# A change to a kernel

A Trainium2 kernel in raw Bass. Each change is traced through the code before it is run; then its result is given, and at the end why.

## The inputs

The reference program's inputs, by name, type and shape:

~~~text
x: float32 [32, 100, 256]
ctx_768: float32 [32, 361, 192]
L0_attn_mu_x: float32 [256]
L0_attn_W_x1: float32 [160, 256]
L0_attn_W_x2: float32 [256, 160]
L0_attn_x_bias: float32 [5, 256]
L0_attn_W_r: float32 [128, 256]
L0_attn_W_k: float32 [128, 256]
L0_attn_W_v: float32 [256, 256]
L0_attn_W_g: float32 [256, 256]
L0_attn_A_w: float32 [64, 256]
L0_attn_B_w: float32 [128, 64]
L0_attn_b_w: float32 [128]
L0_attn_bonus: float32 [4, 32]
L0_attn_gn_weight: float32 [256]
L0_attn_gn_bias: float32 [256]
L0_attn_W_o: float32 [256, 256]
L0_xattn_Wq: float32 [256, 256]
L0_xattn_bq: float32 [256]
L0_xattn_Wk: float32 [192, 256]
L0_xattn_bk: float32 [256]
L0_xattn_Wv: float32 [192, 256]
L0_xattn_bv: float32 [256]
L0_xattn_Wo: float32 [256, 256]
L0_xattn_bo: float32 [256]
L0_ffn_Wr: float32 [8, 256]
L0_ffn_W1: float32 [8, 1024, 256]
L0_ffn_W2: float32 [8, 256, 512]
~~~

## The kernel

This version passes the check below. Parts that the changes do not touch are left out, as marked.

~~~python
from contextlib import ExitStack
import concourse.bass as bass
from concourse import mybir
ALU = mybir.AluOpType
ACT = mybir.ActivationFunctionType
AX = mybir.AxisListType
F32 = mybir.dt.float32
BF16 = mybir.dt.bfloat16
U8 = mybir.dt.uint8
U32 = mybir.dt.uint32
I32 = mybir.dt.int32
BATCH, T, D = 32, 100, 256
EPS = 1e-5
G = 4
GROUPS = BATCH // G
GT = G * T
CC = D // 128
# ... lines 18 to 27 left out
E = 8
# ... lines 29 to 31 left out
TILES = (2 * BATCH * T + E * 127) // 128
ZERO_DMAS = 3
assert TILES % ZERO_DMAS == 0 and E % 2 == 0
def after(eng, semaphore, count):
    if not isinstance(count, int) or count > 0:
        eng.wait_ge(semaphore, count)
def stage_mixer(nc, w, x, x1, zeros, blank, slot_rows, zeroed):
    with ExitStack() as ctx:
        def sb(name, shape, dt=F32):
            return ctx.enter_context(nc.sbuf_tensor(name, shape, dt))
        def sem(name):
            return ctx.enter_context(nc.semaphore(name))
# ... lines 44 to 60 left out
        ident = sb("ident", [T, T])
        power = sb("power", [T, 16])
        eps = sb("eps", [T, 16])
        stats = sb("stats", [T, G, 6])
        mean_var = sb("mean_var", [T, G, 2])
        rstd = sb("rstd", [T, G])
        xn = sb("xn", [T, G, D])
        xn_t = sb("xn_t", [128, CC, G, T + 1])
# ... lines 69 to 90 left out
        bank_f = [ctx.enter_context(nc.psum_tensor(f"bank_f{i}", [128, 512], F32)) for i in range(4)]
        bank_l = [ctx.enter_context(nc.psum_tensor(f"bank_l{i}", [128, 512], F32)) for i in range(2)]
        bank_t = [ctx.enter_context(nc.psum_tensor(f"bank_t{i}", [128, 512], F32)) for i in range(2)]
        x_loaded = sem("x_loaded")
        w_loaded = sem("w_loaded")
        consts = sem("consts")
        waited = sem("waited")
        stats_done = sem("stats_done")
        mv_done = sem("mv_done")
        eps_added = sem("eps_added")
        rstd_done = sem("rstd_done")
        xn_done = sem("xn_done")
# ... lines 103 to 117 left out
        q_done = sem("q_done")
# ... lines 119 to 189 left out
        def _(pool):
# ... lines 191 to 232 left out
            def body(g, p, more):
                first = isinstance(g, int) and g == 0
# ... lines 235 to 259 left out
        def _(act):
# ... lines 261 to 264 left out
            def front(g, p, piece):
# ... lines 266 to 303 left out
                if piece == 7:
                    for i in range(2):
                        act.wait_ge(g_summed, g * 2 + i + 1)
                        after(act, gate_done, 2 * g)
                        src = bank_f[i][0:T].rearrange("p (b d) -> p b d", b=2)
                        act.activation(tanh_g[:, 2 * i:2 * i + 2], src, ACT.Tanh, scale=0.5).then_inc(tanh_done, 1)
                        act.activation(half_g[:, 2 * i:2 * i + 2], src, ACT.Copy, scale=0.5).then_inc(gate_in, 1)
            def heads(g, p, lv):
# ... lines 312 to 316 left out
                for h in range(3):
                    rows = slice(RK * h, RK * h + RK)
                    if lv == 0:
                        src, dst = q[rows, p, :, 0:T], q_heads[rows, 0, h]
                    else:
                        src = odd(q[rows, p], lv)
# ... lines 323 to 329 left out
            def turned(g):
# ... lines 331 to 333 left out
            def body(g, p, more):
                first = isinstance(g, int) and g == 0
# ... lines 336 to 347 left out
        def _(dve):
# ... lines 349 to 371 left out
            def norm_apply(g):
                dve.wait_ge(rstd_done, g + 1)
                after(dve, xn_turned, g * CC)
                for j in range(G):
                    dve.tensor_scalar(xn[:, j], rows_of(g, j, 1), mean_var[:, j, 0:1], rstd[:, j:j + 1],
                                      ALU.subtract, ALU.mult).then_inc(xn_done, 1)
            def front(g, p, piece):
                if piece == 1:
                    dve.wait_ge(xn_t_done, (g + 1) * CC)
                    dve.tensor_tensor(delta[:].rearrange("p c b t -> p (c b) t"),
                                      xn_t[:, :, :, 0:T].rearrange("p c b t -> p (c b) t"),
                                      xn_t[:, :, :, 1:T + 1].rearrange("p c b t -> p (c b) t"),
                                      ALU.subtract).then_inc(delta_done, 1)
                    dve.wait_ge(delta_done, g + 1)
                    for c in range(CC):
                        dve.scalar_tensor_tensor(xz[:, c], delta[:, c], mu_x[:, c:c + 1],
                                                 xn_t[:, c, :, 1:T + 1], ALU.mult, ALU.add).then_inc(xz_done, 1)
# ... lines 389 to 393 left out
                if piece == 7:
                    for i in range(2):
# ... lines 396 to 398 left out
                        dve.scalar_tensor_tensor(gate[:, p, 2 * i:2 * i + 2], tanh_g[:, 2 * i:2 * i + 2], 1.0,
                                                 half_g[:, 2 * i:2 * i + 2], ALU.add,
                                                 ALU.mult).then_inc(gate_done, 1)
            def heads(g, p, lv):
                rows = slice(RK * 3, RK * 4)
                if lv == 0:
                    dve.wait_ge(q_done, g + 1)
# ... lines 406 to 408 left out
                if lv == 0:
                    dve.tensor_scalar(q_heads[rows, 0, 3], q[rows, p, :, 0:T], bonus[rows, 0:1], None,
                                      ALU.mult).then_inc(heads_dve, 1)
                else:
                    src = odd(q[rows, p], lv)
                    dst = q_heads[rows, lv % 2, 3, :, 0:COLS[lv]].rearrange("p b (s h) -> p b s h", s=src.shape[2])
                    dve.tensor_copy(dst, src).then_inc(heads_dve, 1)
# ... lines 416 to 423 left out
            def decay_q(g, p, lv):
# ... lines 425 to 432 left out
                dve.tensor_tensor(qv[:, :, 1], qv[:, :, 1], tv[:, :, 0:1].to_broadcast([128, nseg, half]),
                                  ALU.mult).then_inc(q_decayed, 1)
                after(dve, k_decayed, g * (LEVELS - 2) + lv - 2)
                dve.tensor_tensor(total[:, (lv + 1) % 2, 0:nseg], tv[:, :, 0], tv[:, :, 1],
                                  ALU.mult).then_inc(total_done, 1)
            def decay_k(g, p, lv):
                half, nseg, qv, kv, tv = seg_views(p, lv)
                dve.wait_ge(level_summed, (g * LEVELS + lv) * G)
                dve.tensor_tensor(kv[:, :, 0], kv[:, :, 0], tv[:, :, 1:2].to_broadcast([128, nseg, half]),
                                  ALU.mult).then_inc(k_decayed, 1)
            def collect(g, lv):
                if lv == 0:
                    for j in range(G):
                        dve.wait_ge(level_summed, g * LEVELS * G + j + 1)
                        after(dve, o_summed, 2 * g)
                        dve.sem_inc(waited, 1)
# ... lines 449 to 452 left out
                for i in range(2):
                    dve.wait_ge(level_summed, (g * LEVELS + lv) * G + 2 * i + 2)
                    cols = COLS[lv]
                    src = bank_l[i][0:T, 0:8 * cols].rearrange("p (n c) -> p n c", n=8)
                    dst = attn[:, 2 * i:2 * i + 2].rearrange("p b h t -> p (b h) t")
                    if lv == LEVELS - 1:
                        dve.tensor_copy(dst[0:64, :, 64:T], src[0:64]).then_inc(attn_done, 1)
                    elif lv == LEVELS - 2:
                        dve.tensor_copy(dst[0:32, :, 32:64], src[0:32, :, 0:32]).then_inc(attn_done, 1)
                        dve.tensor_copy(dst[64:96, :, 96:T], src[64:96, :, 32:36]).then_inc(attn_done, 1)
                    else:
# ... lines 464 to 467 left out
                        dve.sem_inc(waited, 1)
                        dve.copy_predicated(to[:, :, :, 1], mask.unsqueeze(1).to_broadcast([T, 8, nseg, half]),
                                            src.rearrange("p n (s h) -> p n s h", h=half)).then_inc(attn_done, 1)
            def head_stats(g):
# ... lines 472 to 476 left out
                dve.sem_inc(waited, 1)
                for n in range(G * RH):
                    dve.bn_aggr(gn_mv[:, n], gn_stats[:, n]).then_inc(gn_mv_done, 1)
            def head_scale(g):
                dve.wait_ge(gn_mv_done, (g + 1) * G * RH)
                after(dve, o_turned, 2 * g)
                for i in range(2):
                    out = normed[:, 2 * i:2 * i + 2].rearrange("p b (h v) -> p (b h) v", h=RH)
                    dve.tensor_tensor(out, bank_t[i][0:T].rearrange("p (n v) -> p n v", v=RV),
                                      gn_mv[:, 8 * i:8 * i + 8, 0:1].to_broadcast([T, 8, RV]),
                                      ALU.subtract).then_inc(centred, 1)
                dve.wait_ge(gn_rstd_done, g + 1)
                for i in range(2):
                    out = normed[:, 2 * i:2 * i + 2].rearrange("p b (h v) -> p (b h) v", h=RH)
                    dve.wait_ge(centred, g * 2 + i + 1)
                    dve.tensor_tensor(out, out, gn_rstd[:, 8 * i:8 * i + 8].unsqueeze(2).to_broadcast([T, 8, RV]),
                                      ALU.mult).then_inc(scaled, 1)
            def residual(g):
                for i in range(2):
                    dve.wait_ge(out_summed, g * 2 + i + 1)
                    res = rows_of(g, 2 * i, 2)
                    dve.tensor_tensor(res, res, bank_t[i][0:T], ALU.add).then_inc(x1_done, 1)
# ... lines 499 to 505 left out
            def body(g, p, more):
                first = isinstance(g, int) and g == 0
# ... lines 508 to 536 left out
        def _(pe):
            pe.wait_ge(w_loaded, 16 * len(WEIGHTS))
            pe.wait_ge(consts, CONSTS)
# ... lines 540 to 549 left out
            def front(g, piece):
# ... lines 551 to 557 left out
                if piece == 0:
                    after(pe, gate_in, 2 * g)
                    pe.wait_ge(xn_done, (g + 1) * G)
# ... lines 561 to 584 left out
                if piece == 4:
                    mixed_ready(1)
                    project(bank_f[3], w_a, 1, a_summed)
                    pe.wait_ge(q_done, g + 1)
# ... lines 589 to 662 left out
            def body(g, p, more):
                first = isinstance(g, int) and g == 0
# ... lines 665 to 668 left out
                for s in range(LEVELS):
                    level(g, p, s)
                    if s == 6 and not first:
                        turn_out(g - 1)
                    if s == 7 and not first:
                        project_out(g - 1)
                    if more and s > 0:
# ... lines 676 to 680 left out
def every_batch(eng, body):
    for b in (0, 1):
        body(b, b, True, True)
    with eng.Fori(1, BATCH // 2 - 1) as i:
        for p in range(2):
# ... lines 686 to 692 stand in the diff
        def sem(name):
            return ctx.enter_context(nc.semaphore(name))
        w_q = sb("xw_q", [128, CC, D])
# ... lines 696 to 699 left out
        b_k = sb("xb_k", [128, CC])
        b_v = sb("xb_v", [128, D])
        b_o = sb("xb_o", [T, D])
        ident = sb("xident", [128, 128])
        ident_b = sb("xident_b", [T, T], BF16)
# ... lines 705 to 710 stand in the diff
        mean_var = sb("xmean_var", [T, 2])
        rstd = sb("xrstd", [T, 1])
        xn = sb("xxn", [T, D])
        xn_t = sb("xxn_t", [128, CC, T])
# ... lines 715 to 725 left out
        neg_diag = sb("neg_diag", [T, 2, 4, T], BF16)
        prob = sb("prob", [128, 2, 3, 4 * T])
        r_den = sb("r_den", [T, NH])
# ... lines 729 to 734 stand in the diff
        bank_o = ctx.enter_context(nc.psum_tensor("bank_o", [128, NH, 17], F32))
        bank_m = ctx.enter_context(nc.psum_tensor("bank_m", [128, 512], F32))
        names = ("w_loaded consts waited sp_waited kv_loaded stats_done mv_done eps_added rstd_done xn_done "
                 "xn_turned xn_t_done q_summed q_done q_high q_rest q_mid q_low q_stacked "
# ... lines 739 to 754 stand in the diff
        @block.sync
        def _(sp):
            def until(semaphore, count):
                if not isinstance(count, int) or count > 0:
                    sp.wait_ge(semaphore, count)
                    sp.sem_inc(sp_waited, 1)
            def load(b, p):
                until(kv_loaded, 16 * b)
                until(v_done, 3 * (b - 1))
                sp.dma_start(kv[:, p], w["ctx_t"][bass.ds(b, 1)].rearrange("o (c p) n -> p (o c) n", c=2)
                             ).then_inc(kv_loaded, 16)
            def stack(b, p):
                def spread(dst, part, slots, parts, c, done):
                    for slot in slots:
                        row = 16 * slot + 8 * c
                        sp.dma_start(dst[row:row + 8, p], part[:, parts, c]).then_inc(done, 16)
# ... lines 771 to 788 left out
            for tile, src in WEIGHTS:
                sp.dma_start(tile[:], src).then_inc(w_loaded, 16)
# ... lines 791 to 793 left out
            def body(b, p, more, more2):
# ... lines 795 to 798 left out
                if isinstance(b, int) and b < 2:
                    for e in range(b * E // 2, (b + 1) * E // 2):
                        sp.dma_start(w1[:, e], w["w1"][:, e]).then_inc(w1_loaded, 16)
            every_batch(sp, body)
        @block.gpsimd
        def _(pool):
            pool.memset(power[:], -0.5).then_inc(consts, 1)
            pool.memset(eps[:], EPS).then_inc(consts, 1)
            pool.memset(ones_b[:], 1.0).then_inc(consts, 1)
            pool.memset(val[:], 0.0).then_inc(consts, 1)
            pool.wait_ge(w_loaded, 16 * len(WEIGHTS))
            pool.wait_ge(consts, 4)
            pool.memset(val[:, :, :, :, 16:17], 1.0).then_inc(consts, 1)
            pool.tensor_copy(ident_b[:], ident[0:T, 0:T]).then_inc(consts, 1)
            pool.tensor_scalar(b_q4[:], b_q[:], 0.25, None, ALU.mult).then_inc(consts, 1)
            pool.wait_ge(consts, CONSTS)
            def norm(b):
                pool.wait_ge(mv_done, b + 1)
# ... lines 817 to 822 stand in the diff
                after(pool, k_stacked, STACKED * b)
                pool.tensor_tensor(kr[:, c], kf[:, c], k_part[:, 0, c], ALU.subtract).then_inc(k_rest, 1)
                pool.tensor_tensor(k_part[:, 1, c], kf[:, c], k_part[:, 0, c], ALU.subtract).then_inc(k_mid, 1)
                pool.wait_ge(k_rest, n)
                pool.wait_ge(k_mid, n)
                pool.tensor_tensor(k_part[:, 2, c], kr[:, c], k_part[:, 1, c], ALU.subtract).then_inc(k_low, 1)
            def split_q(b):
                pool.wait_ge(q_high, b + 1)
                after(pool, q_stacked, STACKED * b)
                pool.tensor_tensor(qr[:], qf[:], q_part[:, 0], ALU.subtract).then_inc(q_rest, 1)
                pool.tensor_tensor(q_part[:, 1], qf[:], q_part[:, 0], ALU.subtract).then_inc(q_mid, 1)
                pool.wait_ge(q_rest, b + 1)
                pool.wait_ge(q_mid, b + 1)
                pool.tensor_tensor(q_part[:, 2], qr[:], q_part[:, 1], ALU.subtract).then_inc(q_low, 1)
            def diag(b, t):
# ... lines 838 to 840 left out
                pool.tensor_tensor(neg_diag[:, t % 2], ident_b[:].unsqueeze(1).to_broadcast([T, 4, T]),
                                   neg_max[:, 4 * t:4 * t + 4].unsqueeze(2).to_broadcast([T, 4, T]),
                                   ALU.mult).then_inc(diag_done, 1)
# ... lines 844 to 850 left out
            def body(b, p, more, more2):
                if more:
# ... lines 853 to 857 left out
                after(pool, x_done, b - 1)
                pool.tensor_tensor(resid[:, p], x1[:, b, :] if isinstance(b, int) else
                                   x1[:, bass.ds(b, 1), :].rearrange("p o d -> p (o d)"), b_o[:],
# ... lines 861 to 871 stand in the diff
            def keys(b, c):
                n = CC * b + c + 1
                act.wait_ge(k_summed, n)
                after(act, k_low, n - CC)
                act.activation(kf[:, c], bank_m[:, 0:S], ACT.Identity, bias=b_k[:, c:c + 1]).then_inc(k_done, 1)
            def keys_high(b, c):
# ... lines 878 to 880 left out
                act.activation(k_part[:, 0, c], kf[:, c], ACT.Copy).then_inc(k_high, 1)
            def turned(b):
                act.wait_ge(xn_turned, b + 1)
                act.activation(xn_t[:], bank_m[:, 0:CC * T].rearrange("p (c t) -> p c t", c=CC),
                               ACT.Copy).then_inc(xn_t_done, 1)
            def queries(b):
                act.wait_ge(q_summed, b + 1)
                after(act, q_low, b)
                for c in range(CC):
                    act.activation(qf[:, c], bank_m[:, c * T:(c + 1) * T], ACT.Identity, bias=b_q4[:, c:c + 1],
                                   scale=0.25).then_inc(q_done, 1)
                act.wait_ge(q_done, CC * (b + 1))
                after(act, q_stacked, STACKED * b)
                act.activation(q_part[:, 0], qf[:], ACT.Copy).then_inc(q_high, 1)
# ... lines 895 to 898 left out
                    act.activation(prob[0:KEYS[c], t % 2, c], bank_st[c][0:KEYS[c], 0:4 * T],
                                   ACT.Exp).then_inc(exp_done, 1)
            def heads_turn(b):
# ... lines 902 to 907 stand in the diff
                keys_high(b, 0)
                keys(b, 1)
                keys_high(b, 1)
                queries(b)
            def body(b, p, more, more2):
                first = isinstance(b, int) and b == 0
                for t in range(4):
                    if more2 and t >= 2:
# ... lines 916 to 921 stand in the diff
                    if more2 and t == 3:
                        queries(b + 2)
                    if more2 and t >= 2:
# ... lines 925 to 930 stand in the diff
            def row(b):
                return x1[:, b, :] if isinstance(b, int) else x1[:, bass.ds(b, 1), :].rearrange("p o d -> p (o d)")
            def moments(b):
                dve.bn_stats(stats[:], row(b)).then_inc(stats_done, 1)
                dve.wait_ge(stats_done, b + 1)
                dve.sem_inc(waited, 1)
                dve.bn_aggr(mean_var[:], stats[:]).then_inc(mv_done, 1)
            def norm(b):
                dve.wait_ge(rstd_done, b + 1)
                dve.tensor_scalar(xn[:], row(b), mean_var[:, 0:1], rstd[:, 0:1], ALU.subtract,
                                  ALU.mult).then_inc(xn_done, 1)
            def values(b, p, c):
                dve.wait_ge(v_summed, 3 * b + max(c + 1, 2))
                dve.tensor_tensor(val[0:KEYS[c], p, c, :, 0:16],
                                  bank_v[0:KEYS[c], (c % 2) * D:(c % 2 + 1) * D].rearrange("p (h d) -> p h d", d=16),
                                  b_v[0:KEYS[c], :].rearrange("p (h d) -> p h d", d=16),
                                  ALU.add).then_inc(v_done, 1)
# ... lines 948 to 960 left out
            def normalise(b):
                dve.wait_ge(pv_summed, 4 * (b + 1))
                dve.reciprocal(r_den[:], bank_o[0:T, :, 16]).then_inc(den_done, 1)
# ... lines 964 to 969 stand in the diff
                dve.tensor_tensor(row(b), resid[:, p], bank_m[0:T, 0:D], ALU.add).then_inc(x_done, 1)
            moments(0)
            norm(0)
            for c in range(3):
                values(0, 0, c)
            moments(1)
# ... lines 976 to 979 left out
            def body(b, p, more, more2):
                first = isinstance(b, int) and b == 0
                for t in range(4):
                    n = 4 * b + t
# ... lines 984 to 995 stand in the diff
                        maxima(n + 1, (t + 1) % 4, 1)
                        negated(n + 1, (t + 1) % 4)
                    if t == 0 and not first:
                        normalise(b - 1)
                    if t == 0 and more:
                        values(b + 1, 1 - p, 0)
                        values(b + 1, 1 - p, 1)
                    if t == 1 and more:
                        values(b + 1, 1 - p, 2)
# ... lines 1005 to 1011 stand in the diff
            pe.wait_ge(consts, CONSTS)
            def keys(b, p, c):
                if c == 0:
                    pe.wait_ge(kv_loaded, 16 * (b + 1))
                    after(pe, q_done, CC * b)
                    after(pe, x_done, b - 2)
                else:
                    pe.wait_ge(xn_t_done, b + 1)
                for i in range(2):
                    mm = pe.matmul(bank_m[:, 0:S], w_k[:, i, c * 128:(c + 1) * 128], kv[:, p, i],
                                   start=(i == 0), stop=(i == 1))
                mm.then_inc(k_summed, 1)
            def turn(b):
                pe.wait_ge(xn_done, b + 1)
                pe.wait_ge(k_done, CC * b + 1)
                for c in range(CC):
                    mm = pe.transpose(bank_m[:, c * T:(c + 1) * T], xn[:, c * 128:(c + 1) * 128], ident[0:T, 0:T])
# ... lines 1029 to 1036 left out
            def values(b, p, c):
                if c == 0:
                    after(pe, v_done, 3 * b)
                if c == 2:
                    pe.wait_ge(v_done, 3 * b + 2)
                for i in range(2):
                    mm = pe.matmul(bank_v[0:KEYS[c], (c % 2) * D:(c % 2 + 1) * D],
                                   kv[:, p, i, KEY0[c]:KEY0[c] + KEYS[c]], w_v[:, i], start=(i == 0), stop=(i == 1))
                mm.then_inc(v_summed, 1)
# ... lines 1046 to 1079 left out
            def out_turn(b, reader, count):
                pe.wait_ge(heads_done, b + 1)
                pe.wait_ge(reader, count)
                for c in range(CC):
                    mm = pe.transpose(bank_m[:, c * T:(c + 1) * T], heads[:, c * 128:(c + 1) * 128], ident[0:T, 0:T])
                mm.then_inc(heads_turned, 1)
            def out_project(b):
                pe.wait_ge(heads_t_done, b + 1)
# ... lines 1088 to 1093 stand in the diff
                keys(b, b, 1)
                queries(b)
                if b == 0:
                    for c in range(3):
                        values(0, 0, c)
            scores(0, 0, 0, 0)
# ... lines 1100 to 1105 stand in the diff
                    go = t < 3 or more
                    if go:
                        scores(nb, np_, nt, 0)
                    for c in range(3):
                        scores_t(n, p, t, c)
                    if not (first and t == 0):
                        weigh(b if t else b - 1, p if t else 1 - p, (t - 1) % 4)
                    if go:
                        scores(nb, np_, nt, 1)
# ... lines 1115 to 1131 stand in the diff
                        turn(b + 2)
                    if more2 and t == 3:
                        queries(b + 2)
            every_batch(pe, body)
# ... lines 1136 to 1165 stand in the diff
        one_hot = sb("one_hot", [T, 2, BATCH, E])
        pairs = sb("pairs", [T, BATCH, E])
        totals = sb("totals", [T, BATCH, E])
# ... lines 1169 to 1171 left out
        n_tiles = sb("n_tiles", [T, E])
        end_tile = sb("end_tile", [T, E])
        base = sb("base", [T, E])
# ... lines 1175 to 1195 stand in the diff
        gap_done = sem("gap_done")
# ... lines 1197 to 1203 stand in the diff
        def _(sp):
            for tile, src in LOADS:
                sp.dma_start(tile[:], src).then_inc(w_loaded, 16)
            sp.dma_start(ident128[:], w["ident128"]).then_inc(w2_loaded, 16)
            for e in range(E):
# ... lines 1209 to 1226 stand in the diff
                        in_=xn[:, b, :], in_offset=None).then_inc(scattered, 16)
            pool.wait_ge(scattered, 16 * 2 * BATCH)
        @block.scalar
        def _(act):
            act.wait_ge(gap_done, 1)
            act.activation(gap_exp[:], gap[:], ACT.Exp).then_inc(exp_done, 1)
# ... lines 1233 to 1257 stand in the diff
            pe.matmul(bank_n[0:T, 0:BE], ones[:], flat, start=True, stop=True).then_inc(counted, 1)
        @block.vector
        def _(dve):
            count = [0]
            def then(ins):
                count[0] += 1
# ... lines 1264 to 1293 stand in the diff
                then(dve.tensor_tensor(one_hot[:, c], index_f[:, :, c:c + 1].to_broadcast([T, BATCH, E]),
                                       iota_e[:].unsqueeze(1).to_broadcast([T, BATCH, E]), ALU.is_equal))
            dve.tensor_tensor(pairs[:], one_hot[:, 0], one_hot[:, 1], ALU.add).then_inc(pairs_done, 1)
            dve.wait_ge(exp_done, 1)
            then(dve.tensor_scalar(gap[:], gap_exp[:], 1.0, None, ALU.add))
            then(dve.reciprocal(weights[:, 0], gap[:]))
            then(dve.tensor_tensor(weights[:, 1], weights[:, 0], gap_exp[:], ALU.mult))
            dve.wait_ge(counted, 2)
            then(dve.tensor_copy(totals[:].rearrange("p b e -> p (b e)"), bank_n[0:T, 0:BE]))
            for e in range(E):
                then(dve.tensor_tensor_scan(running[:, :, e], ones[:, 0:BATCH], totals[:, :, e], 0.0,
                                            ALU.mult, ALU.add))
            then(dve.tensor_tensor(needs[:], running[:, BATCH - 1, :].unsqueeze(2).to_broadcast([T, E, EXPERT_TILES]),
                                   iota_full[:].unsqueeze(1).to_broadcast([T, E, EXPERT_TILES]), ALU.is_gt))
            then(dve.tensor_reduce(n_tiles[:], needs[:], AX.X, ALU.add))
            then(dve.tensor_tensor_scan(end_tile[:], ones[:, 0:E], n_tiles[:], 0.0, ALU.mult, ALU.add))
            then(dve.tensor_tensor(base[:], end_tile[:], n_tiles[:], ALU.subtract))
            then(dve.tensor_scalar(base[:], base[:], 128.0, None, ALU.mult))
            then(dve.tensor_tensor(position[:], running[:], totals[:], ALU.subtract))
            then(dve.tensor_tensor(position[:].rearrange("p b e -> p (b e)"),
                                   position[:].rearrange("p b e -> p (b e)"), bank_c[0:T, 0:BE], ALU.add))
            then(dve.tensor_tensor(position[:], position[:], base[:].unsqueeze(1).to_broadcast([T, BATCH, E]),
                                   ALU.add))
            for c in range(2):
# ... lines 1318 to 1323 stand in the diff
            then(dve.tensor_scalar(expert_f[:], expert_f[:], float(E - 1), None, ALU.min))
            then(dve.tensor_copy(tile_expert[:], expert_f[0:1, :]))
def stage_experts(nc, w1, w1_loaded, w2, ident, w2_loaded, tile_expert, slot_rows, slot_out):
    with ExitStack() as ctx:
        def sb(name, shape, dt=F32):
            return ctx.enter_context(nc.sbuf_tensor(name, shape, dt))
        def sem(name):
            return ctx.enter_context(nc.semaphore("e_" + name))
# ... lines 1332 to 1338 left out
        bank_x = ctx.enter_context(nc.psum_tensor("ebank_x", [128, 512], F32))
# ... lines 1340 to 1344 left out
        turned = sem("turned")
# ... lines 1346 to 1354 left out
        waited = sem("waited")
# ... lines 1356 to 1367 left out
        def _(sp):
            def until(semaphore, count):
                if not isinstance(count, int) or count > 0:
                    sp.wait_ge(semaphore, count)
                    sp.sem_inc(waited, 1)
            def body(i, u, bank):
                until(turned, i - 2)
                until(loaded, 16 * i)
                sp.dma_start(rows[:, u], slot_rows[bass.ds(i * 128, 128), :]).then_inc(loaded, 16)
            every_tile(sp, body)
        @block.tensor
        def _(pe):
            pe.wait_ge(w1_loaded, 16 * E)
            pe.wait_ge(w2_loaded, 16 * (E + 1))
            def first(i, u, bank):
# ... lines 1383 to 1386 left out
                mm.then_inc(turned, 1)
            def up(i, u, bank):
# ... lines 1389 to 1391 left out
                pe.sem_inc(pe_waited, 1)
# ... lines 1393 to 1405 left out
            def out(i, u):
# ... lines 1407 to 1409 left out
                pe.sem_inc(pe_waited, 1)
# ... lines 1411 to 1427 left out
        def _(act):
            def body(i, u, bank):
# ... lines 1430 to 1434 left out
                act.activation(hidden_t[:, u], bank_h[:].rearrange("p (f n) -> p f n", f=FC),
                               ACT.Copy).then_inc(hidden_t_done, 1)
            every_tile(act, body)
        @block.vector
        def _(dve):
            def turn(i, u):
                dve.wait_ge(turned, i + 1)
# ... lines 1442 to 1448 left out
            def body(i, u, bank):
# ... lines 1450 to 1455 left out
                dve.tensor_tensor(hidden[:, u], silu[:, u], bank_v[bank][:], ALU.mult).then_inc(hidden_done, 1)
# ... lines 1457 to 1463 left out
        def _(pool):
            def body(i, u, bank):
                pool.wait_ge(result_done, i + 1)
                after(pool, stored, 16 * i)
                pool.sem_inc(pool_waited, 1)
                pool.dma_start(slot_out[bass.ds(i * 128, 128), :], result[:, u]).then_inc(stored, 16)
            every_tile(pool, body)
            pool.wait_ge(stored, 16 * TILES)
def stage_combine(nc, x1, slots, weights, slot_out, out):
    with ExitStack() as ctx:
        def sem(name):
            return ctx.enter_context(nc.semaphore("c_" + name))
# ... lines 1476 to 1493 left out
        def _(dve):
            for b in range(BATCH):
                dve.wait_ge(gathered[b % U], 32 * (b // U + 1))
                dve.scalar_tensor_tensor(x1[:, b, :], got[:, b % U, 0], weights[:, 0, b:b + 1], x1[:, b, :],
                                         ALU.mult, ALU.add).then_inc(half, 1)
                dve.wait_ge(half, b + 1)
                dve.scalar_tensor_tensor(x1[:, b, :], got[:, b % U, 1], weights[:, 1, b:b + 1], x1[:, b, :],
                                         ALU.mult, ALU.add).then_inc(summed, 1)
        @block.sync
        def _(sp):
            for b in range(0, BATCH, 4):
                sp.wait_ge(summed, b + 4)
                sp.dma_start(out[b:b + 4].rearrange("b t d -> t b d"), x1[:, b:b + 4, :]).then_inc(stored, 16)
            sp.wait_ge(stored, 16 * BATCH // 4)
def decoder_layer(nc, w, out):
    with ExitStack() as ctx:
# ... lines 1510 to 1515 stand in the diff
        tile_expert = sb("tile_expert", [1, TILES], I32)
        zeros = sb("zeros", [128, D])
        slot_rows = nc.dram_tensor("slot_rows", (TILES * 128, D), F32, kind="Internal").ap()
        slot_out = nc.dram_tensor("slot_out", (TILES * 128, D), F32, kind="Internal").ap()
        zeroed = ctx.enter_context(nc.semaphore("zeroed"))
        blank = ctx.enter_context(nc.semaphore("blank"))
        w1_loaded = ctx.enter_context(nc.semaphore("w1_loaded"))
# ... lines 1523 to 1532 stand in the diff
    import numpy as np
    return np.ascontiguousarray(a.reshape(-1, 128, a.shape[-1]).transpose(1, 0, 2))
def padded(a, rows, cols):
# ... lines 1536 to 1598 left out
~~~

## The check

Each version is built for the chip and then run in the instruction-level simulator with its race detector on. The run must end, and the outputs must be finite and agree with the reference within bounds. A version can fail by a data race, a semaphore race, a deadlock, NaN or inf, wrong values, a read of memory that it has not written, or a refusal by the build. The simulator fills memory that was never written with NaN and refuses most reads of bytes that still belong to an earlier tile. The race detector takes semaphore waits and drains, with what follows from them, as order. Queue order serves between TensorE's matmuls and transposes, except in the row-tile case below; on another engine it does not order a compute instruction's write after an earlier compute instruction's read, whatever the distance. It also counts as data races, when nothing orders them, two engines on one PSUM bank and 32-partition quadrant, reads included; two matmuls from different row tiles of one tiling mode into one bank and quadrant; and two Pool instructions in which different Q7 cores both read or both write the same 16 partitions, the cores being counted from each operand's start partition. A wait on an engine's compute instruction covers its earlier compute instructions. Most reads of SBUF or PSUM bytes last written under another tensor's name are refused, padding included.

## Change 1, to the kernel above

~~~diff
--- before.py
+++ after.py
@@ -686,7 +686,7 @@
             body(2 * i + p, p, True, True)
     for b in (BATCH - 2, BATCH - 1):
         body(b, b % 2, b + 1 < BATCH, False)
-def stage_attention(nc, w, x1, w1, w1_loaded):
+def stage_attention(nc, w, x1, moments_kept, logits, w1, w1_loaded):
     with ExitStack() as ctx:
         def sb(name, shape, dt=F32):
             return ctx.enter_context(nc.sbuf_tensor(name, shape, dt))
@@ -705,6 +705,7 @@
         ones_b = sb("xones_b", [T, 128], BF16)
         power = sb("xpower", [T, 1])
         eps = sb("xeps", [T, 1])
+        w_router = sb("w_router", [128, CC, E])
         b_q4 = sb("xb_q4", [128, CC])
         kv = sb("kv", [KC, 2, 2, S])
         stats = sb("xstats", [T, 6])
@@ -729,6 +730,10 @@
         heads = sb("heads", [T, D])
         heads_t = sb("heads_t", [128, CC, T])
         resid = sb("resid", [T, 2, D])
+        stats3 = sb("stats3", [T, 6])
+        moment3 = sb("moment3", [T, 3])
+        xn3 = sb("xn3", [T, D])
+        xn3_t = sb("xn3_t", [128, CC, T])
         bank_s = ctx.enter_context(nc.psum_tensor("bank_s", [128, 2, 512], F32))
         bank_st = [ctx.enter_context(nc.psum_tensor(f"bank_st{i}", [128, 512], F32)) for i in range(3)]
         bank_v = ctx.enter_context(nc.psum_tensor("bank_v", [128, 512], F32))
@@ -739,16 +744,18 @@
                  "k_summed k_done k_high k_rest k_mid k_low k_stacked v_summed v_done "
                  "s_summed max_done neg_done diag_done st_summed clipped shifted exp_done pv_summed "
                  "den_done heads_done heads_turned heads_t_done out_summed bias_added "
-                 "x_done")
+                 "x_done stats3_done mv3_done eps3_added rstd3_done xn3_done kept xn3_turned xn3_t_done l_summed l_done")
         sems = {n: sem("x_" + n) for n in names.split()}
         (w_loaded, consts, waited, sp_waited, kv_loaded, stats_done, mv_done, eps_added, rstd_done, xn_done,
          xn_turned, xn_t_done, q_summed, q_done, q_high, q_rest, q_mid, q_low, q_stacked,
          k_summed, k_done, k_high, k_rest, k_mid, k_low, k_stacked, v_summed, v_done,
          s_summed, max_done, neg_done, diag_done, st_summed, clipped, shifted, exp_done, pv_summed,
          den_done, heads_done, heads_turned, heads_t_done, out_summed, bias_added,
-         x_done) = sems.values()
+         x_done, stats3_done, mv3_done, eps3_added, rstd3_done, xn3_done, kept, xn3_turned, xn3_t_done, l_summed,
+         l_done) = sems.values()
         WEIGHTS = [(w_q, w["xq"]), (w_k, w["xk"]), (w_v, w["xv"]), (w_o, w["xo"]), (b_q, w["xbq"]),
-                   (b_k, w["xbk"]), (b_v, w["xbv"]), (b_o, w["xbo"]), (ident, w["ident128"])]
+                   (b_k, w["xbk"]), (b_v, w["xbv"]), (b_o, w["xbo"]), (ident, w["ident128"]),
+                   (w_router, w["router"])]
         CONSTS = 7
         STACKED = 6 * CC * 16
         block = ctx.enter_context(nc.Block())
@@ -817,6 +824,11 @@
                 pool.tensor_tensor(rstd[:], mean_var[:, 1:2], eps[:], ALU.add).then_inc(eps_added, 1)
                 pool.wait_ge(eps_added, b + 1)
                 pool.tensor_tensor(rstd[:], rstd[:], power[:], ALU.pow).then_inc(rstd_done, 1)
+            def norm3(b):
+                pool.wait_ge(mv3_done, b + 1)
+                pool.tensor_tensor(moment3[:, 2:3], moment3[:, 1:2], eps[:], ALU.add).then_inc(eps3_added, 1)
+                pool.wait_ge(eps3_added, b + 1)
+                pool.tensor_tensor(moment3[:, 2:3], moment3[:, 2:3], power[:], ALU.pow).then_inc(rstd3_done, 1)
             def split_k(b, c):
                 n = CC * b + c + 1
                 pool.wait_ge(k_high, n)
@@ -861,11 +873,14 @@
                                    ALU.add).then_inc(bias_added, 1)
                 diag(b, 2)
                 diag(b, 3)
+                if not (isinstance(b, int) and b == 0):
+                    norm3(b - 1)
                 if more2:
                     split_k(b + 2, 0)
                 if more:
                     diag(b + 1, 0)
             every_batch(pool, body)
+            norm3(BATCH - 1)
         @block.scalar
         def _(act):
             act.wait_ge(consts, CONSTS)
@@ -902,6 +917,10 @@
                 act.wait_ge(heads_turned, b + 1)
                 act.activation(heads_t[:], bank_m[:, 0:CC * T].rearrange("p (c t) -> p c t", c=CC),
                                ACT.Copy).then_inc(heads_t_done, 1)
+            def turned3(b):
+                act.wait_ge(xn3_turned, b + 1)
+                act.activation(xn3_t[:], bank_m[:, 0:CC * T].rearrange("p (c t) -> p c t", c=CC),
+                               ACT.Copy).then_inc(xn3_t_done, 1)
             for b in (0, 1):
                 keys(b, 0)
                 turned(b)
@@ -916,6 +935,8 @@
                         keys(b + 2, t - 2)
                     if t == 1 and not first:
                         heads_turn(b - 1)
+                    if t == 0 and not (isinstance(b, int) and b < 2):
+                        turned3(b - 2)
                     exps(4 * b + t, t)
                     if more2 and t == 2:
                         turned(b + 2)
@@ -925,6 +946,8 @@
                         keys_high(b + 2, t - 2)
             every_batch(act, body)
             heads_turn(BATCH - 1)
+            turned3(BATCH - 2)
+            turned3(BATCH - 1)
         @block.vector
         def _(dve):
             dve.wait_ge(consts, CONSTS)
@@ -964,6 +987,25 @@
                 dve.wait_ge(den_done, b + 1)
                 dve.tensor_tensor(heads[:].rearrange("p (h d) -> p h d", d=16), bank_o[0:T, :, 0:16],
                                   r_den[:].unsqueeze(2).to_broadcast([T, NH, 16]), ALU.mult).then_inc(heads_done, 1)
+            def moments3(b):
+                dve.wait_ge(x_done, b + 1)
+                after(dve, kept, b)
+                dve.sem_inc(waited, 1)
+                dve.bn_stats(stats3[:], row(b)).then_inc(stats3_done, 1)
+                dve.wait_ge(stats3_done, b + 1)
+                dve.sem_inc(waited, 1)
+                dve.bn_aggr(moment3[:, 0:2], stats3[:]).then_inc(mv3_done, 1)
+            def norm3(b):
+                dve.wait_ge(rstd3_done, b + 1)
+                dve.tensor_scalar(xn3[:], row(b), moment3[:, 0:1], moment3[:, 2:3], ALU.subtract,
+                                  ALU.mult).then_inc(xn3_done, 1)
+                dve.tensor_copy(moments_kept[:, bass.ds(b, 1), :].rearrange("p o i -> p (o i)"),
+                                moment3[:]).then_inc(kept, 1)
+            def logits_out(b):
+                dve.wait_ge(l_summed, b + 1)
+                dve.tensor_copy(logits[:, b] if isinstance(b, int) else
+                                logits[:, bass.ds(b, 1), :].rearrange("p o e -> p (o e)"),
+                                bank_m[0:T, 0:E]).then_inc(l_done, 1)
             def residual(b, p):
                 dve.wait_ge(out_summed, b + 1)
                 dve.wait_ge(bias_added, b + 1)
@@ -984,12 +1026,18 @@
                     go = t < 3 or more
                     if go:
                         maxima(n + 1, (t + 1) % 4, 0)
+                    if t == 1 and not (isinstance(b, int) and b < 2):
+                        logits_out(b - 2)
                     if more2 and t == 1:
                         moments(b + 2)
+                    if t == 3 and not first:
+                        moments3(b - 1)
                     for c in range(3):
                         clip(n, c)
                     if more2 and t == 1:
                         norm(b + 2)
+                    if t == 3 and not first:
+                        norm3(b - 1)
                     if t == 2 and not first:
                         residual(b - 1, 1 - p)
                     if go:
@@ -1005,7 +1053,10 @@
             every_batch(dve, body)
             normalise(BATCH - 1)
             residual(BATCH - 1, (BATCH - 1) % 2)
-            dve.wait_ge(x_done, BATCH)
+            moments3(BATCH - 1)
+            logits_out(BATCH - 2)
+            norm3(BATCH - 1)
+            logits_out(BATCH - 1)
         @block.tensor
         def _(pe):
             pe.wait_ge(w_loaded, 16 * len(WEIGHTS))
@@ -1088,6 +1139,18 @@
                 for c in range(CC):
                     mm = pe.matmul(bank_m[0:T, 0:D], heads_t[:, c], w_o[:, c], start=(c == 0), stop=(c == CC - 1))
                 mm.then_inc(out_summed, 1)
+            def turn3(b, reader, count):
+                pe.wait_ge(xn3_done, b + 1)
+                if reader is not None:
+                    pe.wait_ge(reader, count)
+                for c in range(CC):
+                    mm = pe.transpose(bank_m[:, c * T:(c + 1) * T], xn3[:, c * 128:(c + 1) * 128], ident[0:T, 0:T])
+                mm.then_inc(xn3_turned, 1)
+            def route(b):
+                pe.wait_ge(xn3_t_done, b + 1)
+                for c in range(CC):
+                    mm = pe.matmul(bank_m[0:T, 0:E], xn3_t[:, c], w_router[:, c], start=(c == 0), stop=(c == CC - 1))
+                mm.then_inc(l_summed, 1)
             for b in (0, 1):
                 keys(b, b, 0)
                 turn(b)
@@ -1100,6 +1163,7 @@
             scores(0, 0, 0, 1)
             def body(b, p, more, more2):
                 first = isinstance(b, int) and b == 0
+                routed = not (isinstance(b, int) and b < 2)
                 for t in range(4):
                     n = 4 * b + t
                     nb, np_, nt = (b, p, t + 1) if t < 3 else (b + 1, 1 - p, 0)
@@ -1115,17 +1179,24 @@
                     if more and t == 0:
                         values(b + 1, 1 - p, 0)
                         values(b + 1, 1 - p, 1)
+                    if t == 0 and routed:
+                        if more:
+                            turn3(b - 2, q_done, CC * (b + 2))
+                        else:
+                            turn3(b - 2, x_done, BATCH - 2)
                     if t == 1 and not first:
-                        if more:
+                        if routed:
+                            out_turn(b - 1, l_done, b - 1)
+                        else:
                             out_turn(b - 1, q_done, CC * (b + 2))
-                        else:
-                            out_turn(b - 1, x_done, BATCH - 2)
                     if more2 and t >= 2:
                         keys(b + 2, p, t - 2)
                     if more and t == 1:
                         values(b + 1, 1 - p, 2)
                     for c in range(3):
                         shift(n, t, c)
+                    if t == 0 and routed:
+                        route(b - 2)
                     if t == 1 and not first:
                         out_project(b - 1)
                     if more2 and t == 2:
@@ -1136,30 +1207,25 @@
             weigh(BATCH - 1, (BATCH - 1) % 2, 3)
             out_turn(BATCH - 1, x_done, BATCH - 1)
             out_project(BATCH - 1)
-def stage_routing(nc, w, x1, slots, slot_f, weights, tile_expert, slot_rows, zeroed, w2, ident128, w2_loaded):
+            turn3(BATCH - 2, x_done, BATCH)
+            route(BATCH - 2)
+            turn3(BATCH - 1, l_done, BATCH - 1)
+            route(BATCH - 1)
+def stage_routing(nc, w, x1, moments, logits, slots, slot_f, weights, tile_expert, slot_rows, zeroed, w2, ident128, w2_loaded):
     with ExitStack() as ctx:
         def sb(name, shape, dt=F32):
             return ctx.enter_context(nc.sbuf_tensor(name, shape, dt))
         def sem(name):
             return ctx.enter_context(nc.semaphore("r_" + name))
         BE = BATCH * E
-        w_router = sb("w_router", [128, CC, E])
-        ident = sb("rident", [T, T])
         before = sb("before", [T, T])
         ones = sb("rones", [T, T])
         iota_e = sb("iota_e", [T, E])
         iota_full = sb("iota_full", [T, EXPERT_TILES])
         iota_tile = sb("iota_tile", [T, TILES])
-        power = sb("rpower", [T, BATCH])
-        eps = sb("reps", [T, BATCH])
-        stats = sb("rstats", [T, BATCH, 6])
-        mean_var = sb("rmean_var", [T, BATCH, 2])
-        rstd = sb("rrstd", [T, BATCH])
-        xn = sb("rxn", [T, BATCH, D])
-        xn_t = sb("rxn_t", [128, 2, CC, T])
-        logits = sb("logits", [T, BATCH, E])
         top = sb("top", [T, BATCH, 8])
         index = sb("index", [T, BATCH, 8], U32)
+        xn = sb("rxn", [T, BATCH, D])
         index_f = sb("index_f", [T, BATCH, 2])
         gap = sb("gap", [T, BATCH])
         gap_exp = sb("gap_exp", [T, BATCH])
@@ -1175,21 +1241,13 @@
         chosen = sb("chosen", [T, 2, BATCH, E])
         past = sb("past", [T, TILES, E])
         expert_f = sb("expert_f", [T, TILES])
-        bank_t = [ctx.enter_context(nc.psum_tensor(f"rbank_t{i}", [128, 512], F32)) for i in range(2)]
-        bank_l = [ctx.enter_context(nc.psum_tensor(f"rbank_l{i}", [128, 512], F32)) for i in range(2)]
         bank_c = ctx.enter_context(nc.psum_tensor("rbank_c", [128, 512], F32))
         bank_n = ctx.enter_context(nc.psum_tensor("rbank_n", [128, 512], F32))
         w_loaded = sem("w_loaded")
         consts = sem("consts")
-        stats_done = sem("stats_done")
-        mv_done = sem("mv_done")
-        eps_added = sem("eps_added")
-        rstd_done = sem("rstd_done")
         xn_done = sem("xn_done")
-        turned = sem("turned")
-        turned_out = sem("turned_out")
-        l_summed = sem("l_summed")
-        l_done = sem("l_done")
+        top_done = sem("top_done")
+        index_done = sem("index_done")
         exp_done = sem("exp_done")
         pairs_done = sem("pairs_done")
         counted = sem("counted")
@@ -1197,7 +1255,7 @@
         slots_done = sem("slots_done")
         scattered = sem("scattered")
         step = sem("step")
-        LOADS = [(w_router, w["router"]), (ident, w["ident"]), (before, w["before"]),
+        LOADS = [(before, w["before"]),
                  (iota_e, w["iota_e"]), (iota_full, w["iota_full"]), (iota_tile, w["iota_tile"])]
         block = ctx.enter_context(nc.Block())
         @block.sync
@@ -1209,18 +1267,11 @@
                 sp.dma_start(w2[:, e], w["w2"][:, e]).then_inc(w2_loaded, 16)
         @block.gpsimd
         def _(pool):
-            pool.memset(power[:], -0.5).then_inc(consts, 1)
-            pool.memset(eps[:], EPS).then_inc(consts, 1)
             pool.memset(ones[:], 1.0).then_inc(consts, 1)
-            pool.wait_ge(consts, 3)
-            pool.wait_ge(mv_done, BATCH)
-            pool.tensor_tensor(rstd[:], mean_var[:, :, 1], eps[:], ALU.add).then_inc(eps_added, 1)
-            pool.wait_ge(eps_added, 1)
-            pool.tensor_tensor(rstd[:], rstd[:], power[:], ALU.pow).then_inc(rstd_done, 1)
             pool.wait_ge(slots_done, 2)
-            pool.wait_ge(xn_done, BATCH)
             pool.wait_ge(zeroed, 16 * ZERO_DMAS)
             for b in range(BATCH):
+                pool.wait_ge(xn_done, b + 1)
                 for c in range(2):
                     pool.indirect_dma_start(
                         out=slot_rows, out_offset=bass.IndirectOffsetOnAxis(ap=slots[:, c, b:b + 1], axis=0),
@@ -1233,25 +1284,7 @@
         @block.tensor
         def _(pe):
             pe.wait_ge(w_loaded, 16 * len(LOADS))
-            pe.wait_ge(consts, 3)
-            for b in range(BATCH + 1):
-                if b < BATCH:
-                    pe.wait_ge(xn_done, b + 1)
-                    if b >= 2:
-                        pe.wait_ge(turned_out, b - 1)
-                    for c in range(CC):
-                        mm = pe.transpose(bank_t[b % 2][:, c * T:(c + 1) * T], xn[:, b, c * 128:(c + 1) * 128],
-                                          ident[:])
-                    mm.then_inc(turned, 1)
-                if b >= 1:
-                    o = b - 1
-                    pe.wait_ge(turned_out, o + 1)
-                    if o >= 2:
-                        pe.wait_ge(l_done, o - 1)
-                    for c in range(CC):
-                        mm = pe.matmul(bank_l[o % 2][0:T, 0:E], xn_t[:, o % 2, c], w_router[:, c],
-                                       start=(c == 0), stop=(c == CC - 1))
-                    mm.then_inc(l_summed, 1)
+            pe.wait_ge(consts, 1)
             pe.wait_ge(pairs_done, 1)
             flat = pairs[:].rearrange("p b e -> p (b e)")
             pe.matmul(bank_c[0:T, 0:BE], before[:], flat, start=True, stop=True).then_inc(counted, 1)
@@ -1264,30 +1297,13 @@
                 ins.then_inc(step, 1)
                 dve.wait_ge(step, count[0])
             for b in range(BATCH):
-                dve.bn_stats(stats[:, b], x1[:, b, :]).then_inc(stats_done, 1)
+                dve.max(top[:, b], logits[:, b]).then_inc(top_done, 1)
             for b in range(BATCH):
-                dve.wait_ge(stats_done, b + 1)
-                dve.bn_aggr(mean_var[:, b], stats[:, b]).then_inc(mv_done, 1)
+                dve.wait_ge(top_done, b + 1)
+                dve.max_index(index[:, b], top[:, b], logits[:, b]).then_inc(index_done, 1)
+            dve.wait_ge(index_done, BATCH)
             dve.wait_ge(w_loaded, 16 * len(LOADS))
-            dve.wait_ge(rstd_done, 1)
-            for b in range(BATCH + 2):
-                if b < BATCH:
-                    dve.tensor_scalar(xn[:, b], x1[:, b, :], mean_var[:, b, 0:1], rstd[:, b:b + 1],
-                                      ALU.subtract, ALU.mult).then_inc(xn_done, 1)
-                if 1 <= b <= BATCH:
-                    o = b - 1
-                    dve.wait_ge(turned, o + 1)
-                    if o >= 2:
-                        dve.wait_ge(l_summed, o - 1)
-                    dve.tensor_copy(xn_t[:, o % 2], bank_t[o % 2][:, 0:CC * T].rearrange("p (c t) -> p c t", c=CC)
-                                    ).then_inc(turned_out, 1)
-                if b >= 2:
-                    o = b - 2
-                    dve.wait_ge(l_summed, o + 1)
-                    dve.tensor_copy(logits[:, o], bank_l[o % 2][0:T, 0:E]).then_inc(l_done, 1)
-                    dve.wait_ge(l_done, o + 1)
-                    then(dve.max(top[:, o], logits[:, o]))
-                    then(dve.max_index(index[:, o], top[:, o], logits[:, o]))
+            dve.wait_ge(consts, 1)
             dve.tensor_tensor(gap[:], top[:, :, 1], top[:, :, 0], ALU.subtract).then_inc(gap_done, 1)
             then(dve.tensor_copy(index_f[:], index[:, :, 0:2]))
             for c in range(2):
@@ -1318,6 +1334,9 @@
                 then(dve.tensor_tensor(chosen[:, c], one_hot[:, c], position[:], ALU.mult))
                 then(dve.tensor_reduce(slot_f[:, c], chosen[:, c], AX.X, ALU.add))
                 dve.tensor_copy(slots[:, c], slot_f[:, c]).then_inc(slots_done, 1)
+            for b in range(BATCH):
+                dve.tensor_scalar(xn[:, b], x1[:, b, :], moments[:, b, 0:1], moments[:, b, 2:3],
+                                  ALU.subtract, ALU.mult).then_inc(xn_done, 1)
             then(dve.tensor_tensor(past[:], iota_tile[:].unsqueeze(2).to_broadcast([T, TILES, E]),
                                    end_tile[:].unsqueeze(1).to_broadcast([T, TILES, E]), ALU.is_ge))
             then(dve.tensor_reduce(expert_f[:], past[:], AX.X, ALU.add))
@@ -1510,6 +1529,8 @@
         def sb(name, shape, dt=F32):
             return ctx.enter_context(nc.sbuf_tensor(name, shape, dt))
         x1 = sb("residual", [T, BATCH, D])
+        moments_kept = sb("moments_kept", [T, BATCH, 3])
+        logits = sb("logits", [T, BATCH, E])
         slots = sb("slots", [T, 2, BATCH], U32)
         slot_f = sb("slot_f", [T, 2, BATCH])
         weights = sb("weights", [T, 2, BATCH])
@@ -1523,10 +1544,10 @@
         w2_loaded = ctx.enter_context(nc.semaphore("w2_loaded"))
         stage_mixer(nc, w, w["x"], x1, zeros, blank, slot_rows, zeroed)
         w1 = sb("expert_w1", [128, E, CC, 2 * F])
-        stage_attention(nc, w, x1, w1, w1_loaded)
+        stage_attention(nc, w, x1, moments_kept, logits, w1, w1_loaded)
         w2 = sb("expert_w2", [128, E, FC, D])
         ident = sb("eident", [128, 128])
-        stage_routing(nc, w, x1, slots, slot_f, weights, tile_expert, slot_rows, zeroed, w2, ident, w2_loaded)
+        stage_routing(nc, w, x1, moments_kept, logits, slots, slot_f, weights, tile_expert, slot_rows, zeroed, w2, ident, w2_loaded)
         stage_experts(nc, w1, w1_loaded, w2, ident, w2_loaded, tile_expert, slot_rows, slot_out)
         stage_combine(nc, x1, slots, weights, slot_out, out)
 def blocks(a):
~~~

### Trace

1. The diff, hunk by hunk.
- `stage_attention` gains `moments_kept, logits`.
- SBUF gains `w_router` (64 B per partition), `stats3`, `moment3`, `xn3` (1024 B) and `xn3_t` (800 B).
- Ten semaphores are added, and `WEIGHTS` gains one load.
- Pool gains `norm3(b-1)` after `diag(b, 3)`, and a tail call.
- ScalarE gains `turned3(b - 2)` at t=0 (bank_m to xn3_t), and two tail calls.
- VectorE gains `logits_out(b-2)` at t=1, `moments3(b-1)` and `norm3(b-1)` at t=3, and a tail. The final `wait_ge(x_done, BATCH)` goes.
- TensorE gains `turn3` and `route` on bank_m at t=0. `out_turn` takes new readers, and a tail is added.
- Routing loses its norm, transposes, logits and four PSUM banks. It gains `top_done` and `index_done`, and computes `xn` after the slots.
- `decoder_layer` allocates `moments_kept` (384 B) and `logits` (1024 B) and passes both.

2. bank_m at t=0. Does `turn3(b-2, q_done, CC*(b+2))` overwrite unread data? At b=2 the previous writer is `queries(3)` in body 1 at t=3. ScalarE reads it with two increments per batch, so `q_done >= 8` means both reads of batch 3 are done. Mid loop, b=10 needs 24, which is batch 11. At b=30, `more` holds and 64 is batch 31, issued in body 29. Body 30 has no keys or queries, so its last bank_m product is `out_project(29)`, read by `residual(29)`, which makes `x_done` 30. Body 31 waits exactly `x_done, BATCH - 2` = 30. Closed at each end.

3. bank_m from turn3 to out_turn. `route(b-2)` first waits `xn3_t_done, b-1`, so ScalarE has finished its read. `out_turn(b - 1, l_done, b - 1)` waits for `logits_out(b-2)`, whose increment makes `l_done` b-1. At b=2 that is 1, and at b=31 it is 30. Body 1 is not routed and waits `q_done` 6, meaning queries(2) from body 0. `keys(b+2)` still waits `after(pe, x_done, b - 2)` with its own argument b+2, hence x_done >= b, the residual of b-1. No two engines meet on that bank.

4. The tail on bank_m. `out_turn(31, x_done, 31)` follows `out_project(30)`, read by residual(30). `turn3(30, x_done, 32)` follows residual(31). `turn3(31, l_done, 31)` follows `logits_out(30)`. ScalarE runs heads_turn(31), turned3(30), turned3(31), the same order as TensorE.

5. Single-buffered `xn3`: can `norm3(b-1)` on VectorE overwrite it while TensorE still transposes batch b-2? There is no wait on `xn3_turned` in `norm3`. In body b, however, VectorE has passed `dve.wait_ge(l_summed, b + 1)` of `logits_out(b-2)` at t=1, before t=3. That increment is on route(b-2), issued after turn3(b-2), and the wait covers the earlier TensorE instructions. Body 1 writes batch 0, where nothing was read before. In the tail, `logits_out(BATCH - 2)` stands before `norm3(BATCH - 1)`. That ordering carries the buffer.

6. `xn3_t`: turned3(b) overwrites what route(b-1) reads. ScalarE waits `xn3_turned, b+1`, and turn3(b) comes after route(b-1) on TensorE; MATMULs complete in order there, so the wait covers that read.

7. `moment3` and `stats3`. `moments3(b)` waits `after(dve, kept, b)`. `kept` is raised by the copy in norm3(b-1), which follows both the `tensor_scalar` reading `moment3` and the earlier bn_aggr reading `stats3`. Pool writes column 2 only after `mv3_done, b+1`, which follows that wait. The Vector page of the Trainium skill says the DRAIN does not make a same-engine read after write safe. Here bn_stats to bn_aggr has `stats3_done`, and bn_aggr to tensor_scalar goes through mv3_done, Pool and rstd3_done. Pool's add to in-place pow has `eps3_added`. `row(b)` is read after `x_done, b+1`. Ordered throughout.

8. Deadlock, body b at t=0. TensorE issues scores, scores_t, weigh, values, then turn3, which needs `xn3_done` b-1 from norm3(b-2) in body b-1 at t=3. ScalarE's turned3 precedes exps(4b), and TensorE's turn3 precedes shift, so neither waits behind the other. route comes after shift, which needs clip from VectorE at t=0, before logits_out. At t=1 VectorE's maxima needs scores issued at the start of TensorE's t=1. logits_out then releases out_turn, which also needs normalise(b-1) from t=0. No cycle.

9. Deadlock, t=3. Pool reaches norm3(b-1) after diag(b,3), which needs the negated maxima of 4b+3, made by VectorE at t=2. VectorE's moments3 follows residual(b-1) at t=2, so x_done is b. Between moments3 and norm3 stand the clips of 4b+3, which need scores_t, which follows TensorE work that does not need the delayed `split_k(b+2, 0)` in the printed lines. ScalarE's keys(b+2) needs only `k_low` of the previous batch. `diag(b+1,0)` follows norm3 on Pool and needs negated(4b+4), which VectorE issues after norm3. The order agrees. The bodies of scores, shift and stack are left out.

10. Pool tail: norm3(31) waits mv3_done 32, from moments3(31) after residual(31). VectorE then waits `l_summed` 31 from route(30), which needs turned3(30), and turn3(30) needs norm3(30) from body 31. Then rstd3_done 32 comes from Pool, and route(31) follows. It ends.

11. Operands. Transposes take `ident[0:T, 0:T]` from the 128-wide ident. `xn3_t[:, c]` is [128,100] and `w_router[:, c]` is [128,8], giving output [100,8] in one bank, with start on c=0. Pool touches SBUF only, and the tensors start at partition 0. `bass.ds(b, 1)` with an int b appears in printed `load`. All names are new and written before reading: w_router by DMA within `16 * len(WEIGHTS)`; moment3[:,0:2] by bn_aggr and column 2 by Pool before the full copy.

12. Routing. `max` into top[:, b], then `top_done, b+1` before `max_index`, and `index_done` 32 before `index_f`; the top waits cover `gap`. `ones` has a single memset, so consts 1 on TensorE and VectorE matches. LOADS holds four entries and is counted by len. Pool now waits `xn_done, b + 1` per batch after slots_done 2; VectorE produces these needing Pool only for `consts`, whose memset Pool issues before those waits. The removed turned/turned_out/l_summed waits went with their producers. `xn`'s reads of x1 are covered by the later `then` waits on step.

13. Stage boundary: does anything cover the last `logits_out(31)` and the copy raising `kept` to 32? No printed wait follows either one, and the removed `x_done` wait would not have covered them. Routing's first VectorE reads of `logits` come after the block's exit. The order rests on that exit, whose instructions are not printed. If the barrier at the exit drains each engine, the order holds. For `logits[:, 31]`, 31 maxes on other columns also come first, though distance orders nothing. No printed line shows a fault, but this remains the weakest link.

14. Space: at most about 3.3 KB more in attention and 1.4 KB in the mixer, with routing shrinking. The total cannot be formed from the printed lines.

15. Weighing. bank_m, xn3, xn3_t and moment3 all have closing waits at first, middle and last trips, and the engine orders have no cycle. The riskiest new access is the overwrite of `xn3`, closed by `dve.wait_ge(l_summed, b + 1)` in logits_out. The remaining doubt is the unwaited last writes at the block's end, which would show as a data race. The forecast is a pass.

Verdict before the run: it passes the check (chance of passing: 82 in 100).

### Result

The version passed the check.

## Why change 1 passed

A near version was refused by the build:

~~~text
AssertionError: ran out of SBUF while allocating tensor prob (dt.float32[128, 2, 3, 400]); need 9600B, have 8800B (base=220544, top=229344)
  line 1610, in kernel: decoder_layer(nc, w, out)
  line 1540, in decoder_layer: stage_attention(nc, w, x1, xn3, logits, w1, w1_loaded)
  line 728, in stage_attention: prob = sb("prob", [128, 2, 3, 4 * T])
  line 692, in sb: return ctx.enter_context(nc.sbuf_tensor(name, shape, dt))
~~~

From that version to this one (the hunks that bear on the fault; 9 others are left out):

~~~diff
--- before.py
+++ after.py
@@ -732,6 +732,6 @@
         resid = sb("resid", [T, 2, D])
         stats3 = sb("stats3", [T, 6])
-        mean_var3 = sb("mean_var3", [T, 2])
-        rstd3 = sb("rstd3", [T, 1])
+        moment3 = sb("moment3", [T, 3])
+        xn3 = sb("xn3", [T, D])
         xn3_t = sb("xn3_t", [128, CC, T])
         bank_s = ctx.enter_context(nc.psum_tensor("bank_s", [128, 2, 512], F32))
@@ -990,13 +990,16 @@
             def moments3(b):
                 dve.wait_ge(x_done, b + 1)
+                after(dve, kept, b)
+                dve.sem_inc(waited, 1)
                 dve.bn_stats(stats3[:], row(b)).then_inc(stats3_done, 1)
                 dve.wait_ge(stats3_done, b + 1)
                 dve.sem_inc(waited, 1)
-                dve.bn_aggr(mean_var3[:], stats3[:]).then_inc(mv3_done, 1)
+                dve.bn_aggr(moment3[:, 0:2], stats3[:]).then_inc(mv3_done, 1)
             def norm3(b):
                 dve.wait_ge(rstd3_done, b + 1)
-                dve.tensor_scalar(xn3[:, b] if isinstance(b, int) else
-                                  xn3[:, bass.ds(b, 1), :].rearrange("p o d -> p (o d)"), row(b), mean_var3[:, 0:1],
-                                  rstd3[:, 0:1], ALU.subtract, ALU.mult).then_inc(xn3_done, 1)
+                dve.tensor_scalar(xn3[:], row(b), moment3[:, 0:1], moment3[:, 2:3], ALU.subtract,
+                                  ALU.mult).then_inc(xn3_done, 1)
+                dve.tensor_copy(moments_kept[:, bass.ds(b, 1), :].rearrange("p o i -> p (o i)"),
+                                moment3[:]).then_inc(kept, 1)
             def logits_out(b):
                 dve.wait_ge(l_summed, b + 1)
@@ -1052,6 +1055,6 @@
             residual(BATCH - 1, (BATCH - 1) % 2)
             moments3(BATCH - 1)
+            logits_out(BATCH - 2)
             norm3(BATCH - 1)
-            logits_out(BATCH - 2)
             logits_out(BATCH - 1)
         @block.tensor
@@ -1225,4 +1226,5 @@
         top = sb("top", [T, BATCH, 8])
         index = sb("index", [T, BATCH, 8], U32)
+        xn = sb("rxn", [T, BATCH, D])
         index_f = sb("index_f", [T, BATCH, 2])
         gap = sb("gap", [T, BATCH])
@@ -1331,4 +1335,7 @@
                 then(dve.tensor_reduce(slot_f[:, c], chosen[:, c], AX.X, ALU.add))
                 dve.tensor_copy(slots[:, c], slot_f[:, c]).then_inc(slots_done, 1)
+            for b in range(BATCH):
+                dve.tensor_scalar(xn[:, b], x1[:, b, :], moments[:, b, 0:1], moments[:, b, 2:3],
+                                  ALU.subtract, ALU.mult).then_inc(xn_done, 1)
             then(dve.tensor_tensor(past[:], iota_tile[:].unsqueeze(2).to_broadcast([T, TILES, E]),
                                    end_tile[:].unsqueeze(1).to_broadcast([T, TILES, E]), ALU.is_ge))
@@ -1523,5 +1530,5 @@
             return ctx.enter_context(nc.sbuf_tensor(name, shape, dt))
         x1 = sb("residual", [T, BATCH, D])
-        xn3 = sb("xn3", [T, BATCH, D])
+        moments_kept = sb("moments_kept", [T, BATCH, 3])
         logits = sb("logits", [T, BATCH, E])
         slots = sb("slots", [T, 2, BATCH], U32)
~~~

What broke the near version is SBUF space. The near version allocated `xn3 = sb("xn3", [T, BATCH, D])` in `decoder_layer`, so 32 x 256 x 4 = 32768 bytes per partition stayed live through the attention stage. The message says `prob` needs 9600 B (2 x 3 x 400 x 4) and has 8800 (229344 - 220544), which is 800 short. The rule is the builder's, from the message: what is live must fit under `top`.

This version keeps `moments_kept = sb("moments_kept", [T, BATCH, 3])`, 384 bytes. Leaving padding aside, the base at `prob` becomes 220544 - 32768 + 384 = 188160, so 41184 bytes are free. `prob` leaves 31584. `heads`, `heads_t`, `resid`, `stats3`, `moment3`, `xn3` and `xn3_t` take 5732, and `r_den` is small. The normalised rows are recomputed in routing as `xn = sb("rxn", [T, BATCH, D])`.

The price is a single `xn3`. `norm3(b-1)` may overwrite it because `dve.wait_ge(l_summed, b + 1)` in `logits_out(b-2)` comes earlier on VectorE, and `route(b-2)` follows `turn3(b-2)` on TensorE. In the tail, `logits_out(BATCH - 2)` now stands before `norm3(BATCH - 1)`; the near order with one buffer would leave that overwrite unordered (not run). `after(dve, kept, b)` guards `moment3` and `stats3`.

On a chip. No chip run of this version is shown, and a pass in the simulator leaves that open.

The trace in hindsight. The forecast was right. Step 5 decided it: the single `xn3` is closed by the `l_summed` wait, tail included.

Step 14 gave growth of about 3.3 KB and 1.4 KB, which recount as 3332 and 1408 bytes. It left the space question open because the total could not be formed; the near message now supplies the base.

Step 13 is false in "No printed wait follows either one": `logits_out(BATCH - 1)` starts with a wait on `l_summed` after the copy that raises `kept`, though that wait does not cover the copy. In routing `dve.wait_ge(top_done, b + 1)` also follows both writes, and by the rule that a wait on an engine's compute instruction covers its earlier compute instructions it orders the copy before `moments` is read; only the `max` reads of `logits` come before it. Step 13 rested on the unprinted block exit; the pass settles that doubt for the checker.

Steps 8 and 9 rested partly on left-out bodies of `clip`, `shift` and `scores`; the run ended, so no deadlock occurred. Step 9 is false in "needs only `k_low`": ScalarE's `keys` also waits on `k_summed` from TensorE. Step 11 is false in "All names are new": `w_router` and `logits` are tensor names moved out of routing, where the diff removes them.

To carry over. When a per-batch tensor kept across stages is replaced by one buffer plus small statistics, add up the bytes live in the fullest stage, then find the wait, in the loop and in the tail, that puts the last read of that one buffer before its next write.
